# A change to a kernel

A Trainium2 kernel in raw Bass. Each change is traced through the code before it is run; then its result is given, and at the end why.

## The inputs

From the reference program:

~~~python
kernel_name = 'mk_adj_resnorm_d4_adj_64_d46c98'
~~~

The reference program's inputs, by name, type and shape:

~~~text
x: float32 [3327, 64]
adj: float32 [3327, 3327]
L0_gnn_W: float32 [64, 128]
L1_gnn_weight: float32 [64, 64]
L1_gnn_bias: float32 [64]
L2_gnn_W: float32 [128, 64]
L2_gnn_b: float32 [64]
L3_gnn_weight: float32 [64, 64]
L3_gnn_bias: float32 [64]
~~~

## The kernel

This version passes the check below. Parts that the changes do not touch are left out, as marked.

~~~python
import concourse.bass as bass
from concourse import mybir
from contextlib import ExitStack
import numpy as np
P = 128
N = 3327
NT = (N + P - 1) // P
NPAD = NT * P
C = 64
CA = C + 1
CW = 4
W = CW * P
CHUNKS = [(t, min(CW, NT - t)) for t in range(0, NT, CW)]
NC = len(CHUNKS)
NQ = NT // 2
SPLIT = 3
MAX_NEIGH = 100
LN_EPS = 1e-5
MIN_NORM = 1e-15
TANH_CLIP = 1.0 - 1e-05
LN_FLOOR = 1e-18
OFF_ID, OFF_TRI = 0, P
(OFF_W0X, OFF_W0N, OFF_W2X, OFF_W2N, OFF_B1, OFF_B2, OFF_B3, OFF_W1, OFF_W3,
 NPAR) = (2 * P + i * C for i in range(10))
KG = C + 2
DVE_Q = (3, 7, 11)
POOL_Q = tuple(q for q in range(NQ) if q not in DVE_Q)
RING = 8
MK = 5
MR = 2 * MK
WR = 4
def adj_resnorm_program(nc, adjT, xin, xTin, params, out):
    f32, bf16 = mybir.dt.float32, mybir.dt.bfloat16
    u8, i16 = mybir.dt.uint8, mybir.dt.int16
    ALU, ACT, AX = mybir.AluOpType, mybir.ActivationFunctionType, mybir.AxisListType.X
    PAIRS = [(A, J, min(nt, J - I0 + 1), min(nt, J - I0)) for A, (I0, nt) in enumerate(CHUNKS) for J in range(I0, NT)]
    NP_ = len(PAIRS)
    FIRST = [min(k for k, p in enumerate(PAIRS) if p[0] == A) for A in range(NC)]
    LAST = [max(k for k, p in enumerate(PAIRS) if p[0] == A) for A in range(NC)]
    MIRRORS = [sum(1 for p in PAIRS[:k + 1] if p[3]) for k in range(NP_)]
    FLUSH = [(A, max(t, I0 + 1), min(t + CW, NT)) for A, (I0, _) in enumerate(CHUNKS) for t in range(I0, NT, CW)]
    FLUSH_AT = [max(k for k, p in enumerate(PAIRS) if p[0] == A and p[1] < hi) for A, lo, hi in FLUSH]
    FLUSH_OF = {(p[0], p[1]): min(f for f in range(len(FLUSH)) if FLUSH_AT[f] >= k) for k, p in enumerate(PAIRS)}
    SIDE = [(FLUSH_AT[f] + 4, 0, f) for f in range(len(FLUSH))]
    for A in range(NC):
        turns = (4, 5, 6, 8, 9, 10, 11) if A < NC - 3 else (4, 4, 5, 5, 5, 6, 7)
        SIDE += [(LAST[A] + turn, 1 + i, A) for i, turn in enumerate(turns)]
        if A + 1 < NC:
            SIDE += [(FIRST[A] + 1 + i, 8 + i, A + 1) for i in range(3)]
    SIDE.sort()
    LOOP = NP_ + 3
    def side_work(s, steps):
        for turn, step, c in SIDE:
            if step in steps and (turn == s or (s == LOOP - 1 and turn > s)):
                steps[step](c)
    LOADS = [("c", c, q) for c in range(NC) for q in range(NQ)]
# ... lines 57 to 61 left out
    for n, (kind, k, _) in enumerate(LOADS):
        count[n % RING] += 32 if kind == "p" and PAIRS[k][3] else 16
        ARRIVE.append(count[n % RING])
    HUSE = [("m", 0), ("m", 1)]
    for s in range(LOOP):
        if 0 <= s - 2 < NP_ and PAIRS[s - 2][3]:
            HUSE.append(("h", s - 2))
        side_work(s, {9: lambda A: HUSE.extend([("m", 2 * A), ("m", 2 * A + 1)])})
    HB = {use: 6 + i % 2 for i, use in enumerate(HUSE)}
    ctx = ExitStack()
    with ctx:
        def sb(name, shape, dt=f32):
            return ctx.enter_context(nc.sbuf_tensor(name, shape, dt))
        def sem(name):
            return ctx.enter_context(nc.semaphore(name))
        def wait(eng, s, v):
            if v > 0:
                eng.wait_ge(s, v)
        par = sb("par", [P, NPAR])
        XA = sb("XA", [P, NT, CA])
        XB = sb("XB", [P, NT, CA])
        w8 = sb("w8", [P, NT, NPAD], u8)
        ring = sb("ring", [P, RING, 2 * W])
        gramM = sb("gramM", [KG, NPAD])
        gramX = sb("gramX", [P, 2, 2, W])
        mirror = sb("mirror", [P, NPAD])
        scratch = sb("scratch", [P, 15, W])
        pb = sb("pb", [P, 2 * CW * C + 2 * CW * KG + CW * CA])
        tri = sb("tri", [P, P], bf16)
        neg = sb("neg", [P, P], bf16)
        s3 = (mirror[:, 0:NT * SPLIT * C // 2].bitcast(bf16)
              .rearrange("p (t s c) -> p t s c", s=SPLIT, c=C))
        small = sb("small", [P, 16, NT])
        cst = sb("cst", [P, 4])
        one = cst[:, 3:4]
        PS = ctx.enter_context(nc.psum_tensor("PS", [P, 8, W], f32))
        ident = par[:, OFF_ID:OFF_ID + P]
        b_all = lambda off, nt: par[:, off:off + C].unsqueeze(1).to_broadcast([P, nt, C])
        deg, dcl, rdeg0, rdeg2, x2, Bv, coef, Bc, n2, nrm, mean, var, std, rstd, sdot, Av = (
            small[:, i, :] for i in range(16))
        d2b = [scratch[:, i, :] for i in (0, 1)]
        rb = [scratch[:, i, :] for i in (2, 3, 4)]
        tb = d2b
        lpb = [scratch[:, i, :] for i in (5, 6)]
        lmb = [scratch[:, i, :] for i in (7, 8)]
        hb = [scratch[:, i, :] for i in (9, 10)]
        kdb = [scratch[:, i, :] for i in (11, 12)]
        ktb = [scratch[:, i, :] for i in (13, 14)]
        maskb = [scratch[:, i, :].bitcast(bf16).rearrange("p (j w) -> p j w", j=2) for i in (0, 1, 2, 11, 12)]
        runb = [scratch[:, (3, 4, 5, 6, 13)[i // 2], (i % 2) * W // 2:(i % 2 + 1) * W // 2].bitcast(bf16) for i in range(MR)]
        sum_pool = [gramX[:, i, :, :].rearrange("p a w -> p (a w)") for i in (0, 1)]
        sum_dve = [scratch[:, i:i + 2, :].rearrange("p a w -> p (a w)") for i in (7, 9)]
        WB = NT * P // 2
        wide = [scratch[:, :, :].rearrange("p a w -> p (a w)")[:, i * WB:(i + 1) * WB].bitcast(i16)
# ... lines 116 to 118 left out
        accT = mirror[:, NPAD - W:NPAD]
        yb = pb[:, 0:CW * C].rearrange("p (t c) -> p t c", c=C)
        sq = pb[:, CW * C:2 * CW * C].rearrange("p (t c) -> p t c", c=C)
        rf = pb[:, 2 * CW * C:2 * CW * C + 2 * CW * KG].rearrange("p (t a c) -> p t a c", a=2, c=KG)
        pv = pb[:, 2 * CW * C + 2 * CW * KG:].rearrange("p (t c) -> p t c", c=CA)
        sqall = scratch[:, :, :].rearrange("p a w -> p (a w)")[:, 0:NT * C].rearrange("p (t c) -> p t c", c=C)
        s_par, s_x, s_xTin, s_out = sem("s_par"), sem("s_x"), sem("s_xTin"), sem("s_out")
        s_ld = [sem(f"s_ld{i}") for i in range(RING)]
        s_cst = sem("s_cst")
        s_dve, s_act = sem("s_dve"), sem("s_act")
        s_mask, s_run, s_odd, s_w8, s_cnt, s_sumd, s_sump, s_sum, s_xT2, s_xT2c = (
            sem("s_" + n) for n in ("mask", "run", "odd", "w8", "cnt", "sumd", "sump", "sum", "xT2", "xT2c"))
        S_ = {st: {n: sem(f"{n}{st}") for n in ("grp", "accT", "z", "var", "std", "feat", "new", "xT", "xTc",
                                                 "sup")} for st in (0, 2)}
        s_d2, s_D, s_relu, s_v, s_r, s_a, s_l, s_L, s_h, s_hT, s_kd, s_kt, s_agg = (
            sem("q_" + n) for n in ("d2", "D", "relu", "v", "r", "a", "l", "L", "h", "hT", "kd", "kt", "agg"))
        s_mT, s_mc, s_rf, s_t, s_lv, s_go1, s_fl = (sem("q_" + n) for n in ("mT", "mc", "rf", "t", "lv", "go1", "fl"))
# ... lines 136 to 139 left out
        def bc(ap, nt, c=C):
            return ap.unsqueeze(2).to_broadcast([P, nt, c])
        slot = lambda n: ring[:, n % RING, :]
        WACT = [I for I in range(NT) if I % 3 == 2]
        WDVE = [I for I in range(NT) if I % 3 != 2]
        G3 = CHUNKS
        def summed(g):
            c, q = divmod(g, NQ)
            if q in POOL_Q:
                return s_sump, c * (len(POOL_Q) - 1) + max(POOL_Q.index(q), 1)
            return s_sumd, c * len(DVE_Q) + DVE_Q.index(q) + 1
# ... lines 151 to 188 left out
        def arrived(eng, n):
            wait(eng, s_ld[n % RING], ARRIVE[n])
        def tiles():
            for c in range(NC):
                for u in range(NT):
                    yield c * NT + u, c, u, NT - 1 - u
        @block.gpsimd
        def _(pool):
# ... lines 197 to 201 left out
            for c in range(NC):
# ... lines 203 to 208 left out
                for q in POOL_Q[1:]:
                    arrived(pool, c * NQ + q)
                    nc.gpsimd.tensor_tensor(sums, load(0) if q == 1 else sums, load(q), ALU.add).then_inc(s_sump, 1)
                    wait(pool, *summed(c * NQ + q))
            for s in range(NP_ + 3):
                k = s - 1
                if 0 <= k < NP_:
                    w = PAIRS[k][2] * P
                    wait(pool, s_l, k + 1)
                    nc.gpsimd.tensor_tensor(lpb[k % 2][:, 0:w], lpb[k % 2][:, 0:w], lmb[k % 2][:, 0:w],
                                       ALU.subtract).then_inc(s_L, 1)
                k = s - 2
                if 0 <= k < NP_:
                    w = PAIRS[k][2] * P
                    wait(pool, s_h, k + 1)
                    arrived(pool, L1_BASE + k)
                    wait(pool, s_agg, k - 1)
# ... lines 226 to 228 left out
        def _(dve):
            chain = [0]
            def link(ins):
                chain[0] += 1
                ins.then_inc(s_dve, 1)
                dve.wait_ge(s_dve, chain[0])
            v = nc.vector
            def centre(y, lo, hi):
                link(v.reduce_sum(mean[:, lo:hi], y, AX))
                link(v.tensor_scalar(mean[:, lo:hi], mean[:, lo:hi], 1.0 / C, None, ALU.mult))
                return v.tensor_tensor(y, y, bc(mean[:, lo:hi], hi - lo), ALU.subtract)
            def norm_first(y, s, lo, hi, done):
                link(centre(y, lo, hi))
                link(v.tensor_tensor(s, y, y, ALU.mult))
                v.reduce_sum(var[:, lo:hi], s, AX).then_inc(done, 1)
            def norm_last(y, dst, lo, hi):
                link(v.reciprocal(rstd[:, lo:hi], std[:, lo:hi]))
                return v.tensor_tensor(dst, y, bc(rstd[:, lo:hi], hi - lo), ALU.mult)
            def column_sums(c):
                w = 2 * CHUNKS[c][1] * P
                wait(dve, s_sumd, (c + 1) * len(DVE_Q))
                wait(dve, s_sump, (c + 1) * (len(POOL_Q) - 1))
                v.tensor_tensor(sum_dve[c % 2][:, 0:w], sum_dve[c % 2][:, 0:w], sum_pool[c % 2][:, 0:w], ALU.add).then_inc(s_sum, 1)
            def post_b(st, c):
                I0, nt = CHUNKS[c]
                hi = I0 + nt
                q = S_[st]
                X = XA[:, I0:hi, 0:C]
                y, s = yb[:, 0:nt, :], sq[:, 0:nt, :]
                z = PS[:, 6, 0:nt * 2 * C].rearrange("p (t a c) -> p t a c", a=2, c=C)
                wait(dve, q["z"], c + 1)
                if st == 0:
                    link(v.tensor_copy(deg[:, I0:hi], PS[:, 5, 0:nt]))
                    link(v.tensor_scalar(rdeg0[:, I0:hi], deg[:, I0:hi], 1.0, None, ALU.add))
                    link(v.tensor_scalar(rdeg2[:, I0:hi], rdeg0[:, I0:hi], 1.0, None, ALU.max))
                    link(v.reciprocal(rdeg0[:, I0:hi], rdeg0[:, I0:hi]))
                    link(v.reciprocal(rdeg2[:, I0:hi], rdeg2[:, I0:hi]))
                    link(v.tensor_tensor(y, z[:, :, 0, :], bc(rdeg0[:, I0:hi], nt), ALU.mult))
                    link(v.tensor_tensor(y, z[:, :, 1, :], y, ALU.add))
                    link(v.tensor_tensor(y, y, X, ALU.add))
                else:
                    link(v.tensor_tensor(y, z[:, :, 0, :], bc(rdeg2[:, I0:hi], nt), ALU.mult))
                    link(v.tensor_tensor(y, z[:, :, 1, :], y, ALU.add))
                    link(v.tensor_tensor(y, y, b_all(OFF_B2, nt), ALU.add))
                    link(v.tensor_scalar(y, y, 0.0, None, ALU.max))
                    link(v.tensor_tensor(s, y, y, ALU.mult))
                    v.reduce_sum(n2[:, I0:hi], s, AX).then_inc(s_n2, 1)
                    wait(dve, s_nrm, 1 + c + 1)
                    link(v.tensor_scalar(nrm[:, I0:hi], nrm[:, I0:hi], 1e-12, None, ALU.max))
                    link(v.reciprocal(nrm[:, I0:hi], nrm[:, I0:hi]))
                    link(v.tensor_tensor(y, y, bc(nrm[:, I0:hi], nt), ALU.mult))
                    link(v.tensor_tensor(y, y, X, ALU.add))
                centre(y, I0, hi).then_inc(q["var"], 1)
            def post_c(st, c):
                I0, nt = CHUNKS[c]
                hi = I0 + nt
                q = S_[st]
                y, s = yb[:, 0:nt, :], sq[:, 0:nt, :]
                new = XB[:, I0:hi, 0:C]
                wait(dve, q["std"], c + 1)
                norm_last(y, new, I0, hi).then_inc(q["feat"], 1)
            def support(c):
                I0, nt = CHUNKS[c]
                wait(dve, S_[2]["sup"], c + 1)
                z = PS[:, 4, 0:nt * C].rearrange("p (t c) -> p t c", c=C)
                y, s = yb[:, 0:nt, :], sq[:, 0:nt, :]
                sc = float(2 ** (127 - MAX_NEIGH))
                link(v.tensor_scalar(y, z, sc, None, ALU.mult))
                link(v.tensor_copy(s3[:, I0:I0 + nt, 0, :], y))
                link(v.tensor_tensor(s, y, s3[:, I0:I0 + nt, 0, :], ALU.subtract))
                link(v.tensor_copy(s3[:, I0:I0 + nt, 1, :], s))
                v.tensor_tensor(s3[:, I0:I0 + nt, 2, :], s, s3[:, I0:I0 + nt, 1, :],
                                ALU.subtract).then_inc(s_x1, 1)
            v.memset(rf[:, :, 0, C + 1:KG], 1.0)
            v.memset(mirror[C:2 * C, 0:P], 0.0)
            wait(dve, s_par, 16)
            v.tensor_copy(tri[:, :], par[:, OFF_TRI:OFF_TRI + P]).then_inc(s_cst, 1)
            def hooks(st, c, q):
                if c < 0:
                    return
                if q == 3 and st == 0:
                    column_sums(c)
                if q == 6:
                    post_b(st, c)
                if q == 8:
                    post_c(st, c)
                if q == 10 and st == 2:
                    support(c)
            def mask(g):
                if g >= NC * NQ:
                    return
                c, q = divmod(g, NQ)
                w = CHUNKS[c][1] * P
                arrived(dve, g)
                wait(dve, s_cnt, 2 * (g - MK) + 2)
                v.tensor_scalar(maskb[g % MK][:, :, 0:w],
                                slot(g).rearrange("p (j w) -> p j w", j=2)[:, :, 0:w],
                                0.0, None, ALU.not_equal).then_inc(s_mask, 1)
            NG = NC * NQ
# ... lines 328 to 357 left out
            wait(dve, S_[0]["new"], NC)
            link(v.tensor_scalar(dcl[:, :], deg[:, :], 1e-8, None, ALU.max))
            link(v.reciprocal(dcl[:, :], dcl[:, :]))
            link(v.tensor_scalar(Bv[:, :], x2[:, :], -1.0, 1.0, ALU.mult, ALU.add))
            link(v.tensor_scalar(coef[:, :], Bv[:, :], MIN_NORM, 0.5, ALU.max, ALU.mult))
            link(v.tensor_tensor(coef[:, :], coef[:, :], dcl[:, :], ALU.mult))
            v.tensor_tensor(Bc[:, :], Bv[:, :], coef[:, :], ALU.mult).then_inc(s_go1, 1)
            def gram_rows(A):
                I0, nt = CHUNKS[A]
                x2c = x2[:, I0:I0 + nt].unsqueeze(2)
                wait(dve, S_[0]["xT"], NC)
                wait(dve, s_mT, 2 * A)
                for a in (0, 1):
                    v.tensor_copy(rf[:, 0:nt, a, 0:C], XB[:, I0:I0 + nt, 0:C])
                    v.tensor_copy(rf[:, 0:nt, a, C + a:C + a + 1], x2c)
                    last = v.memset(rf[:, 0:nt, a, C + 1 - a:C + 2 - a], 1.0)
                last.then_inc(s_rf, 1)
            def flush(f):
                A, lo, hi = FLUSH[f]
                if lo >= hi:
                    return
                wait(dve, s_agg, FLUSH_AT[f] + 1)
                wait(dve, s_fl, f)
                src = PS[C:2 * C, 2 + f % 2, (lo % CW) * P:(lo % CW + hi - lo) * P]
                dst = mirror[C:2 * C, lo * P:hi * P]
                if A == 0:
                    v.tensor_copy(dst, src).then_inc(s_fl, 1)
                else:
                    v.tensor_tensor(dst, src, dst, ALU.add).then_inc(s_fl, 1)
            def aggregate(A):
                lo, nt = CHUNKS[A]
                hi = lo + nt
                X = XB[:, lo:hi, 0:C]
                rows = PS[:, A % 2, 0:nt * P].rearrange("p (t a c) -> p t a c", a=2, c=C)
                V, U = pv[:, 0:nt, 0:C], pv[:, 0:nt, C:CA]
# ... lines 393 to 405 left out
            def tangent(A):
                lo, nt = CHUNKS[A]
                hi = lo + nt
                z = PS[:, A % 2, 0:nt * C].rearrange("p (t c) -> p t c", c=C)
                wait(dve, s_pz, A + 1)
                link(v.tensor_tensor(XA[:, lo:hi, 0:C], z, b_all(OFF_B1, nt), ALU.add))
                link(v.tensor_tensor(yb[:, 0:nt, :], XA[:, lo:hi, 0:C], XA[:, lo:hi, 0:C], ALU.mult))
                link(v.reduce_sum(n2[:, lo:hi], yb[:, 0:nt, :], AX))
                v.memset(sdot[:, lo:hi], 0.0).then_inc(s_pzr, 1)
            steps = {0: flush, 3: aggregate, 7: tangent, 8: gram_rows}
            gram_rows(0)
            for s in range(LOOP):
                k = s - 1
                if 0 <= k < NP_:
                    w = PAIRS[k][2] * P
                    wait(dve, s_r, k + 1)
                    v.tensor_tensor(tb[k % 2][:, 0:w], d2b[k % 2][:, 0:w], rb[k % 3][:, 0:w], ALU.mult).then_inc(s_t, 1)
                    wait(dve, s_t, k + 1)
                    v.tensor_scalar(tb[k % 2][:, 0:w], tb[k % 2][:, 0:w], TANH_CLIP, None, ALU.min).then_inc(s_a, 1)
                k = s
                if k < NP_:
                    w = PAIRS[k][2] * P
                    wait(dve, s_D, k + 1)
                    wait(dve, s_relu, k + 1)
                    v.scalar_tensor_tensor(rb[k % 3][:, 0:w], PS[:, 4, 0:w], MIN_NORM, d2b[k % 2][:, 0:w],
                                           ALU.max, ALU.mult).then_inc(s_v, 1)
                k = s - 2
                if 0 <= k < NP_:
                    w = PAIRS[k][2] * P
                    wait(dve, s_L, k + 1)
                    wait(dve, s_kd, k - 1)
                    wait(dve, s_hT, MIRRORS[k - 2] if k >= 2 else 0)
                    v.tensor_tensor(hb[k % 2][:, 0:w], lpb[k % 2][:, 0:w], rb[k % 3][:, 0:w], ALU.mult).then_inc(s_h, 1)
                k = s - 3
                if 0 <= k < NP_ and PAIRS[k][3]:
                    wm = PAIRS[k][3] * P
                    wait(dve, s_hT, MIRRORS[k])
# ... lines 443 to 447 left out
            Y = XA[:, :, 0:C]
# ... lines 449 to 460 left out
            def widen(I):
                wait(dve, s_l3, I - WR + 1)
                v.tensor_scalar(wide[I % WR], w8[:, :, I * P:(I + 1) * P], float(P), None,
                                ALU.mult).then_inc(s_wdv, 1)
# ... lines 465 to 489 left out
        def _(act):
            a = nc.scalar
            def copy_accT(st, c):
                nt = CHUNKS[c][1]
                wait(act, S_[st]["grp"], (c + 1) * NQ)
                wait(act, S_[st]["z"], c)
                a.copy(accT[:, 0:nt * P], PS[:, c % 2, 0:nt * P]).then_inc(S_[st]["accT"], 1)
            def deviation(lo, hi, ready, n, done):
                wait(act, ready, n)
                a.activation(std[:, lo:hi], var[:, lo:hi], ACT.Sqrt, bias=cst[:, 0:1], scale=1.0 / C).then_inc(done, 1)
            act_chain = [0]
            def link(ins):
                act_chain[0] += 1
                ins.then_inc(s_act, 1)
                act.wait_ge(s_act, act_chain[0])
            def squares(y, dst, lo, hi):
                for i in range(hi - lo):
                    last = a.activation(sq[:, i, :], y[:, i, :], ACT.Square, accum_out=dst[:, lo + i:lo + i + 1])
                link(last)
            def norm_std(st, c):
                I0, nt = CHUNKS[c]
                if st == 2:
                    wait(act, s_n2, c + 1)
                    a.activation(nrm[:, I0:I0 + nt], n2[:, I0:I0 + nt], ACT.Sqrt).then_inc(s_nrm, 1)
                wait(act, S_[st]["var"], c + 1)
                squares(yb, var, I0, I0 + nt)
                deviation(I0, I0 + nt, S_[st]["var"], c + 1, S_[st]["std"])
            def features(c):
                I0, nt = CHUNKS[c]
                hi = I0 + nt
                wait(act, S_[0]["feat"], c + 1)
                squares(XB[:, I0:hi, 0:C], x2, I0, hi)
                wait(act, S_[0]["xT"], c)
                a.activation(XB[:, I0:hi, C:CA], x2[:, I0:hi].unsqueeze(2), ACT.Identity, bias=1.0)
                a.copy(rf[:, 0:nt, 0, C:C + 1], x2[:, I0:hi].unsqueeze(2))
                a.mul(rf[:, 0:nt, 0, 0:C], XB[:, I0:hi, 0:C], -2.0).then_inc(S_[0]["new"], 1)
            def copy_xT(st, c):
                I0, nt = CHUNKS[c]
                wait(act, S_[st]["xT"], c + 1)
                rows = KG if st == 0 else C
                a.copy(gramM[0:rows, I0 * P:(I0 + nt) * P], PS[0:rows, 7, 0:nt * P]).then_inc(S_[st]["xTc"], 1)
            def hooks(st, c, u):
                if c < 0:
                    return
                if u == 3:
                    copy_accT(st, c)
                if u == 15:
                    norm_std(st, c)
                if u == 18 and st == 0:
                    features(c)
                if u == 22:
                    copy_xT(st, c)
# ... lines 542 to 549 left out
                hooks(0, NC - 1, u)
            def moving_copy(A):
                nt = CHUNKS[A][1]
                for a_ in (0, 1):
                    use = 2 * A + a_
                    wait(act, s_mT, use + 1)
                    wait(act, s_D, FIRST[A - 1] if A >= 2 else 0)
                    a.copy(gramX[0:KG, A % 2, a_, 0:nt * P], PS[0:KG, HB[("m", use)], 0:nt * P]).then_inc(s_mc, 1)
            def acc_copy(A):
                lo, nt = CHUNKS[A]
                wait(act, s_agg, LAST[A] + 1)
                a.copy(mirror[0:C, lo * P:(lo + nt) * P], PS[0:C, A % 2, 0:nt * P]).then_inc(s_pacc, 1)
            def agg_copy(A):
                lo, nt = CHUNKS[A]
                wait(act, s_pT, A + 1)
                a.copy(mirror[0:C, lo * P:(lo + nt) * P], PS[0:C, A % 2, 0:nt * P]).then_inc(s_pTc, 1)
# ... lines 566 to 568 left out
            for s in range(LOOP):
                k = s
                if k < NP_:
                    w = PAIRS[k][2] * P
                    wait(act, s_d2, k + 1)
                    wait(act, s_l, k - 1)
                    a.activation(d2b[k % 2][:, 0:w], PS[:, 5, 0:w], ACT.Relu).then_inc(s_relu, 1)
                k = s - 1
                if 0 <= k < NP_:
                    w = PAIRS[k][2] * P
                    wait(act, s_a, k + 1)
                    wait(act, s_h, k - 1)
                    a.activation(lpb[k % 2][:, 0:w], tb[k % 2][:, 0:w], ACT.Ln, bias=1.0)
                    a.activation(lmb[k % 2][:, 0:w], tb[k % 2][:, 0:w], ACT.Ln, bias=1.0, scale=-1.0).then_inc(s_l, 1)
                k = s
                if k < NP_:
                    w = PAIRS[k][2] * P
                    wait(act, s_v, k + 1)
                    a.activation(rb[k % 3][:, 0:w], rb[k % 3][:, 0:w], ACT.Ln, bias=cst[:, 1:2]).then_inc(s_lv, 1)
                    wait(act, s_lv, k + 1)
                    a.activation(rb[k % 3][:, 0:w], rb[k % 3][:, 0:w], ACT.Exp, scale=-0.5).then_inc(s_r, 1)
                side_work(s, steps)
            wait(act, s_pzr, NC)
            a.activation(nrm[:, :], n2[:, :], ACT.Sqrt).then_inc(s_nrm, 1)
            wait(act, s_v1, 1)
            a.activation(sdot[:, :], nrm[:, :], ACT.Tanh).then_inc(s_th, 1)
            deviation(0, NT, s_v1, 2, s_sd1)
            def widen(I):
                wait(act, s_l3, I - WR + 1)
                a.activation(wide[I % WR], w8[:, :, I * P:(I + 1) * P], ACT.Copy, scale=float(P)).then_inc(s_wac, 1)
# ... lines 599 to 617 left out
        def _(pe):
            T = nc.tensor
            def project(st, c):
                I0, nt = CHUNKS[c]
                WX, WN = (OFF_W0X, OFF_W0N) if st == 0 else (OFF_W2X, OFF_W2N)
# ... lines 623 to 642 left out
            def x_transposes(st, c):
                I0, nt = CHUNKS[c]
                wait(pe, S_[st]["new" if st == 0 else "feat"], c + 1)
                wait(pe, S_[st]["xTc"], c)
                for i in range(nt):
                    src = rf[:, i, 0, :] if st == 0 else XB[:, I0 + i, 0:C]
                    rows = KG if st == 0 else C
                    last = T.transpose(PS[0:rows, 7, i * P:(i + 1) * P], src, ident)
                last.then_inc(S_[st]["xT"], 1)
            def supports(c):
                I0, nt = CHUNKS[c]
                wait(pe, S_[2]["xTc"], c + 1)
                wait(pe, s_x1, 1 + c)
                for i in range(nt):
                    t = I0 + i
                    last = T.matmul(PS[:, 4, i * C:(i + 1) * C], gramM[0:C, t * P:(t + 1) * P],
                                    par[0:C, OFF_W3:OFF_W3 + C], start=True, stop=True)
                last.then_inc(S_[2]["sup"], 1)
            def hooks(st, c, q):
                if c < 0:
                    return
                if q == 4:
                    project(st, c)
                if q == 10:
                    x_transposes(st, c)
                if q == 11 and st == 2:
                    supports(c)
            def stream(st, base):
                sems = S_[st]
                for g in range(NC * NQ):
                    c, q = divmod(g, NQ)
                    w = CHUNKS[c][1] * P
                    J0 = NT - 2 - 2 * q
                    arrived(pe, base + g)
                    if q == 0:
                        wait(pe, sems["accT"], c - 1)
                    for half, jj in ((0, 1), (1, 0)):
                        last = T.matmul(PS[half * C:(half + 1) * C, c % 2, 0:w], XA[:, J0 + jj, 0:C],
                                        slot(base + g)[:, jj * W:jj * W + w], start=(q == 0), stop=(q == NQ - 1),
                                        skip_group_check=True)
                    last.then_inc(sems["grp"], 1)
                    for u in (2 * q, 2 * q + 1) if st == 0 else ():
                        t, jj = c * NT + u, 1 - u % 2
                        bank = PS[:, 2 + t % 3, 0:w]
                        wait(pe, s_mask, g + 1)
                        wait(pe, s_w8, t - 2)
                        last = T.matmul(bank, tri[:, :], maskb[g % MK][:, jj, 0:w], start=True, stop=(u == 0))
                        if u == 1:
                            last = T.matmul(bank, neg[:, :], maskb[g % MK][:, 1, 0:w], start=False, stop=True)
                        elif u > 1:
                            wait(pe, s_run, g if u % 2 == 0 else g + 1)
                            last = T.matmul(bank, neg[:, :], runb[t % MR][:, 0:w], start=False, stop=True)
                        last.then_inc(s_cnt, 1)
                    if st == 2 and g % 2 == 1 and g // 2 < NC:
                        own_transposes(g // 2)
                    hooks(st, c - 1, q)
                for q in range(NQ):
                    hooks(st, NC - 1, q)
            def own_transposes(c):
                I0, nt = CHUNKS[c]
                wait(pe, s_xT2c, c)
                for i in range(nt):
                    last = T.transpose(PS[0:C, 7, i * P:(i + 1) * P], XA[:, I0 + i, 0:C], ident)
                last.then_inc(s_xT2, 1)
# ... lines 707 to 710 left out
            def moving_transposes(A):
                nt = CHUNKS[A][1]
                wait(pe, s_rf, A + 1)
                for a_ in (0, 1):
                    release(("m", 2 * A + a_))
                    for i in range(nt):
                        last = T.transpose(PS[0:KG, HB[("m", 2 * A + a_)], i * P:(i + 1) * P], rf[:, i, a_, :], ident)
                    last.then_inc(s_mT, 1)
            def release(use):
                n = HUSE.index(use)
                if n >= 2:
                    kind, i = HUSE[n - 2]
                    if kind == "m":
                        wait(pe, s_mc, i + 1)
                    else:
                        wait(pe, s_kt, MIRRORS[i])
            def gram(k):
                A, J, nb, _ = PAIRS[k]
                w = nb * P
                G = gramM[:, J * P:(J + 1) * P]
                wait(pe, s_mc, 2 * A + 2)
                wait(pe, s_relu, k)
                T.matmul(PS[:, 5, 0:w], G, gramX[0:KG, A % 2, 1, 0:w], start=True, stop=True).then_inc(s_d2, 1)
                wait(pe, s_v, k)
                T.matmul(PS[:, 4, 0:w], G, gramX[0:KG, A % 2, 0, 0:w], start=True, stop=True).then_inc(s_D, 1)
            def sum_rows(A):
                lo, nt = CHUNKS[A]
                wait(pe, s_pacc, A + 1)
                wait(pe, s_fl, max(f for f in range(len(FLUSH)) if FLUSH[f][0] <= A and FLUSH[f][1] < lo + nt) + 1)
                for i in range(nt):
                    last = T.transpose(PS[:, A % 2, i * P:(i + 1) * P], mirror[:, (lo + i) * P:(lo + i + 1) * P], ident)
                last.then_inc(s_prow, 1)
            def agg_transposes(A):
                wait(pe, s_pagg, A + 1)
                for i in range(CHUNKS[A][1]):
                    last = T.transpose(PS[0:C, A % 2, i * P:(i + 1) * P], sq[:, i, :], ident)
                last.then_inc(s_pT, 1)
            def agg_project(A):
                lo, nt = CHUNKS[A]
                wait(pe, s_pTc, A + 1)
                for i in range(nt):
                    last = T.matmul(PS[:, A % 2, i * C:(i + 1) * C], mirror[0:C, (lo + i) * P:(lo + i + 1) * P],
                                    par[0:C, OFF_W1:OFF_W1 + C], start=True, stop=True)
                last.then_inc(s_pz, 1)
            steps = {2: sum_rows, 4: agg_transposes, 6: agg_project, 9: moving_transposes}
            wait(pe, S_[0]["xTc"], NC)
            wait(pe, s_w8, NC * NT)
            wait(pe, s_go1, 1)
            moving_transposes(0)
            gram(0)
            for s in range(LOOP):
                if s + 1 < NP_:
                    gram(s + 1)
                k = s - 2
                if 0 <= k < NP_:
                    wait(pe, s_h, k + 1)
                    if PAIRS[k][3]:
                        release(("h", k))
                        for i in range(PAIRS[k][3]):
                            last = T.transpose(PS[:, HB[("h", k)], i * P:(i + 1) * P], hb[k % 2][:, i * P:(i + 1) * P], ident)
                        last.then_inc(s_hT, 1)
                k = s - 3
                if 0 <= k < NP_:
                    A, J, nb, nm = PAIRS[k]
                    I0 = CHUNKS[A][0]
# ... lines 776 to 787 left out
                                            ktb[k % 2][:, i * P:(i + 1) * P], start=(J == FLUSH[f][1] and i == 0),
                                            stop=(i == nm - 1), skip_group_check=True)
                    last.then_inc(s_agg, 1)
                side_work(s, steps)
            wait(pe, s_x1, 1)
            stream(2, L2_BASE)
            wait(pe, s_x1, 1 + NC)
# ... lines 795 to 808 left out
_INPUTS = ("adjT", "xin", "xT", "params")
def kernel(x, adj, L0_gnn_W, L1_gnn_weight, L1_gnn_bias, L2_gnn_W, L2_gnn_b, L3_gnn_weight, L3_gnn_bias):
# ... lines 811 to 816 left out
    rows = lambda b: np.broadcast_to(np.asarray(b), (P, C))
# ... lines 818 to 823 left out
    xT = np.ascontiguousarray(np.pad(np.asarray(x), ((0, pad), (0, 0))).T)
    arrays = {"adjT": adjT, "xin": xin, "xT": xT, "params": params}
    nc = bacc.Bacc("TRN2", target_bir_lowering=False, num_devices=1)
    args = [nc.dram_tensor(n, arrays[n].shape, mybir.dt.float32, kind="ExternalInput").ap() for n in _INPUTS]
    out = nc.dram_tensor("out", (P, NT, C), mybir.dt.float32, kind="ExternalOutput").ap()
# ... lines 829 to 833 left out
~~~

## The check

Each version is built for the chip and then run in the instruction-level simulator with its race detector on. The run must end, and the outputs must be finite and agree with the reference within bounds. A version can fail by a data race, a semaphore race, a deadlock, NaN or inf, wrong values, a read of memory that it has not written, or a refusal by the build. The simulator fills memory that was never written with NaN and refuses most reads of bytes that still belong to an earlier tile.

## Change 1, to the kernel above

~~~diff
--- before.py
+++ after.py
@@ -23,6 +23,9 @@
 (OFF_W0X, OFF_W0N, OFF_W2X, OFF_W2N, OFF_B1, OFF_B2, OFF_B3, OFF_W1, OFF_W3,
  NPAR) = (2 * P + i * C for i in range(10))
 KG = C + 2
+BP = 96
+NBP = SPLIT * SPLIT
+KR = BP + NBP
 DVE_Q = (3, 7, 11)
 POOL_Q = tuple(q for q in range(NQ) if q not in DVE_Q)
 RING = 8
@@ -41,14 +44,14 @@
     FLUSH = [(A, max(t, I0 + 1), min(t + CW, NT)) for A, (I0, _) in enumerate(CHUNKS) for t in range(I0, NT, CW)]
     FLUSH_AT = [max(k for k, p in enumerate(PAIRS) if p[0] == A and p[1] < hi) for A, lo, hi in FLUSH]
     FLUSH_OF = {(p[0], p[1]): min(f for f in range(len(FLUSH)) if FLUSH_AT[f] >= k) for k, p in enumerate(PAIRS)}
-    SIDE = [(FLUSH_AT[f] + 4, 0, f) for f in range(len(FLUSH))]
+    SIDE = [(FLUSH_AT[f] + 6, 0, f) for f in range(len(FLUSH))]
     for A in range(NC):
-        turns = (4, 5, 6, 8, 9, 10, 11) if A < NC - 3 else (4, 4, 5, 5, 5, 6, 7)
+        turns = (6, 7, 8, 10, 11, 12, 13) if A < NC - 3 else (6, 6, 7, 7, 7, 8, 9)
         SIDE += [(LAST[A] + turn, 1 + i, A) for i, turn in enumerate(turns)]
         if A + 1 < NC:
             SIDE += [(FIRST[A] + 1 + i, 8 + i, A + 1) for i in range(3)]
     SIDE.sort()
-    LOOP = NP_ + 3
+    LOOP = NP_ + 5
     def side_work(s, steps):
         for turn, step, c in SIDE:
             if step in steps and (turn == s or (s == LOOP - 1 and turn > s)):
@@ -62,11 +65,11 @@
     for n, (kind, k, _) in enumerate(LOADS):
         count[n % RING] += 32 if kind == "p" and PAIRS[k][3] else 16
         ARRIVE.append(count[n % RING])
-    HUSE = [("m", 0), ("m", 1)]
+    HUSE = [("m", 0)]
     for s in range(LOOP):
-        if 0 <= s - 2 < NP_ and PAIRS[s - 2][3]:
-            HUSE.append(("h", s - 2))
-        side_work(s, {9: lambda A: HUSE.extend([("m", 2 * A), ("m", 2 * A + 1)])})
+        if 0 <= s - 4 < NP_ and PAIRS[s - 4][3]:
+            HUSE.append(("h", s - 4))
+        side_work(s, {9: lambda A: HUSE.append(("m", A))})
     HB = {use: 6 + i % 2 for i, use in enumerate(HUSE)}
     ctx = ExitStack()
     with ctx:
@@ -82,11 +85,12 @@
         XB = sb("XB", [P, NT, CA])
         w8 = sb("w8", [P, NT, NPAD], u8)
         ring = sb("ring", [P, RING, 2 * W])
-        gramM = sb("gramM", [KG, NPAD])
-        gramX = sb("gramX", [P, 2, 2, W])
+        gramM = sb("gramM", [P, NPAD])
+        gramX = sb("gramX", [P, 2, W])
         mirror = sb("mirror", [P, NPAD])
-        scratch = sb("scratch", [P, 15, W])
-        pb = sb("pb", [P, 2 * CW * C + 2 * CW * KG + CW * CA])
+        scratch = sb("scratch", [P, 17, W])
+        pb = sb("pb", [P, 2 * CW * C + 2 * CW * KR + CW * CA])
+        parts = sb("parts", [P, SPLIT, NT], bf16)
         tri = sb("tri", [P, P], bf16)
         neg = sb("neg", [P, P], bf16)
         s3 = (mirror[:, 0:NT * SPLIT * C // 2].bitcast(bf16)
@@ -99,8 +103,10 @@
         b_all = lambda off, nt: par[:, off:off + C].unsqueeze(1).to_broadcast([P, nt, C])
         deg, dcl, rdeg0, rdeg2, x2, Bv, coef, Bc, n2, nrm, mean, var, std, rstd, sdot, Av = (
             small[:, i, :] for i in range(16))
-        d2b = [scratch[:, i, :] for i in (0, 1)]
-        rb = [scratch[:, i, :] for i in (2, 3, 4)]
+        factor = lambda J: gramM[BP:KR, J * P:J * P + P // 2].bitcast(bf16)
+        factorX = lambda A, w: gramX[BP:KR, A % 2, 0:w // 2].bitcast(bf16)
+        d2b = [scratch[:, i, :] for i in (0, 1, 15)]
+        rb = [scratch[:, i, :] for i in (2, 3, 4, 16)]
         tb = d2b
         lpb = [scratch[:, i, :] for i in (5, 6)]
         lmb = [scratch[:, i, :] for i in (7, 8)]
@@ -109,7 +115,7 @@
         ktb = [scratch[:, i, :] for i in (13, 14)]
         maskb = [scratch[:, i, :].bitcast(bf16).rearrange("p (j w) -> p j w", j=2) for i in (0, 1, 2, 11, 12)]
         runb = [scratch[:, (3, 4, 5, 6, 13)[i // 2], (i % 2) * W // 2:(i % 2 + 1) * W // 2].bitcast(bf16) for i in range(MR)]
-        sum_pool = [gramX[:, i, :, :].rearrange("p a w -> p (a w)") for i in (0, 1)]
+        sum_pool = [b.rearrange("p a w -> p (a w)") for b in (gramX[:, :, :], scratch[:, 15:17, :])]
         sum_dve = [scratch[:, i:i + 2, :].rearrange("p a w -> p (a w)") for i in (7, 9)]
         WB = NT * P // 2
         wide = [scratch[:, :, :].rearrange("p a w -> p (a w)")[:, i * WB:(i + 1) * WB].bitcast(i16)
@@ -119,8 +125,8 @@
         accT = mirror[:, NPAD - W:NPAD]
         yb = pb[:, 0:CW * C].rearrange("p (t c) -> p t c", c=C)
         sq = pb[:, CW * C:2 * CW * C].rearrange("p (t c) -> p t c", c=C)
-        rf = pb[:, 2 * CW * C:2 * CW * C + 2 * CW * KG].rearrange("p (t a c) -> p t a c", a=2, c=KG)
-        pv = pb[:, 2 * CW * C + 2 * CW * KG:].rearrange("p (t c) -> p t c", c=CA)
+        rf = pb[:, 2 * CW * C:2 * CW * C + 2 * CW * KR].rearrange("p (t a c) -> p t a c", a=2, c=KR)
+        pv = pb[:, 2 * CW * C + 2 * CW * KR:].rearrange("p (t c) -> p t c", c=CA)
         sqall = scratch[:, :, :].rearrange("p a w -> p (a w)")[:, 0:NT * C].rearrange("p (t c) -> p t c", c=C)
         s_par, s_x, s_xTin, s_out = sem("s_par"), sem("s_x"), sem("s_xTin"), sem("s_out")
         s_ld = [sem(f"s_ld{i}") for i in range(RING)]
@@ -128,7 +134,7 @@
         s_dve, s_act = sem("s_dve"), sem("s_act")
         s_mask, s_run, s_odd, s_w8, s_cnt, s_sumd, s_sump, s_sum, s_xT2, s_xT2c = (
             sem("s_" + n) for n in ("mask", "run", "odd", "w8", "cnt", "sumd", "sump", "sum", "xT2", "xT2c"))
-        S_ = {st: {n: sem(f"{n}{st}") for n in ("grp", "accT", "z", "var", "std", "feat", "new", "xT", "xTc",
+        S_ = {st: {n: sem(f"{n}{st}") for n in ("grp", "accT", "z", "var", "std", "feat", "x2", "fac", "new", "xT", "xTc",
                                                  "sup")} for st in (0, 2)}
         s_d2, s_D, s_relu, s_v, s_r, s_a, s_l, s_L, s_h, s_hT, s_kd, s_kt, s_agg = (
             sem("q_" + n) for n in ("d2", "D", "relu", "v", "r", "a", "l", "L", "h", "hT", "kd", "kt", "agg"))
@@ -211,13 +217,13 @@
                     nc.gpsimd.tensor_tensor(sums, load(0) if q == 1 else sums, load(q), ALU.add).then_inc(s_sump, 1)
                     wait(pool, *summed(c * NQ + q))
             for s in range(NP_ + 3):
-                k = s - 1
+                k = s - 2
                 if 0 <= k < NP_:
                     w = PAIRS[k][2] * P
                     wait(pool, s_l, k + 1)
                     nc.gpsimd.tensor_tensor(lpb[k % 2][:, 0:w], lpb[k % 2][:, 0:w], lmb[k % 2][:, 0:w],
                                        ALU.subtract).then_inc(s_L, 1)
-                k = s - 2
+                k = s - 3
                 if 0 <= k < NP_:
                     w = PAIRS[k][2] * P
                     wait(pool, s_h, k + 1)
@@ -287,6 +293,21 @@
                 new = XB[:, I0:hi, 0:C]
                 wait(dve, q["std"], c + 1)
                 norm_last(y, new, I0, hi).then_inc(q["feat"], 1)
+            def factor_parts(c):
+                I0, nt = CHUNKS[c]
+                hi = I0 + nt
+                B, r = Bv[:, I0:hi], Av[:, I0:hi]
+                wait(dve, S_[0]["x2"], c + 1)
+                link(v.tensor_scalar(B, x2[:, I0:hi], -1.0, 1.0, ALU.mult, ALU.add))
+                link(v.tensor_copy(parts[:, 0, I0:hi], B))
+                link(v.tensor_tensor(r, B, parts[:, 0, I0:hi], ALU.subtract))
+                link(v.tensor_copy(parts[:, 1, I0:hi], r))
+                link(v.tensor_tensor(parts[:, 2, I0:hi], r, parts[:, 1, I0:hi], ALU.subtract))
+                wait(dve, S_[0]["xT"], c)
+                for i in range(SPLIT):
+                    o = BP + SPLIT * i
+                    last = v.tensor_copy(rf[:, 0:nt, 0, o:o + SPLIT], bc(parts[:, i, I0:hi], nt, SPLIT))
+                last.then_inc(S_[0]["fac"], 1)
             def support(c):
                 I0, nt = CHUNKS[c]
                 wait(dve, S_[2]["sup"], c + 1)
@@ -299,7 +320,9 @@
                 link(v.tensor_copy(s3[:, I0:I0 + nt, 1, :], s))
                 v.tensor_tensor(s3[:, I0:I0 + nt, 2, :], s, s3[:, I0:I0 + nt, 1, :],
                                 ALU.subtract).then_inc(s_x1, 1)
+            link(v.memset(rf[:, :, :, :], 0.0))
             v.memset(rf[:, :, 0, C + 1:KG], 1.0)
+            v.memset(rf[:, :, 1, C:C + 1], 1.0)
             v.memset(mirror[C:2 * C, 0:P], 0.0)
             wait(dve, s_par, 16)
             v.tensor_copy(tri[:, :], par[:, OFF_TRI:OFF_TRI + P]).then_inc(s_cst, 1)
@@ -312,6 +335,8 @@
                     post_b(st, c)
                 if q == 8:
                     post_c(st, c)
+                if q == 10 and st == 0:
+                    factor_parts(c)
                 if q == 10 and st == 2:
                     support(c)
             def mask(g):
@@ -358,19 +383,18 @@
             wait(dve, S_[0]["new"], NC)
             link(v.tensor_scalar(dcl[:, :], deg[:, :], 1e-8, None, ALU.max))
             link(v.reciprocal(dcl[:, :], dcl[:, :]))
-            link(v.tensor_scalar(Bv[:, :], x2[:, :], -1.0, 1.0, ALU.mult, ALU.add))
             link(v.tensor_scalar(coef[:, :], Bv[:, :], MIN_NORM, 0.5, ALU.max, ALU.mult))
             link(v.tensor_tensor(coef[:, :], coef[:, :], dcl[:, :], ALU.mult))
             v.tensor_tensor(Bc[:, :], Bv[:, :], coef[:, :], ALU.mult).then_inc(s_go1, 1)
             def gram_rows(A):
                 I0, nt = CHUNKS[A]
-                x2c = x2[:, I0:I0 + nt].unsqueeze(2)
-                wait(dve, S_[0]["xT"], NC)
-                wait(dve, s_mT, 2 * A)
-                for a in (0, 1):
-                    v.tensor_copy(rf[:, 0:nt, a, 0:C], XB[:, I0:I0 + nt, 0:C])
-                    v.tensor_copy(rf[:, 0:nt, a, C + a:C + a + 1], x2c)
-                    last = v.memset(rf[:, 0:nt, a, C + 1 - a:C + 2 - a], 1.0)
+                hi = I0 + nt
+                wait(dve, s_mT, A)
+                v.tensor_copy(rf[:, 0:nt, 1, 0:C], XB[:, I0:hi, 0:C])
+                v.tensor_copy(rf[:, 0:nt, 1, C + 1:KG], x2[:, I0:hi].unsqueeze(2))
+                rows = rf[:, 0:nt, 1, BP:KR].rearrange("p t (a b) -> p t a b", b=SPLIT)
+                for i in range(SPLIT):
+                    last = v.tensor_copy(rows[:, :, :, i], bc(parts[:, i, I0:hi], nt, SPLIT))
                 last.then_inc(s_rf, 1)
             def flush(f):
                 A, lo, hi = FLUSH[f]
@@ -419,24 +443,25 @@
                 if 0 <= k < NP_:
                     w = PAIRS[k][2] * P
                     wait(dve, s_r, k + 1)
-                    v.tensor_tensor(tb[k % 2][:, 0:w], d2b[k % 2][:, 0:w], rb[k % 3][:, 0:w], ALU.mult).then_inc(s_t, 1)
+                    v.tensor_tensor(tb[k % 3][:, 0:w], d2b[k % 3][:, 0:w], rb[k % 4][:, 0:w], ALU.mult).then_inc(s_t, 1)
                     wait(dve, s_t, k + 1)
-                    v.tensor_scalar(tb[k % 2][:, 0:w], tb[k % 2][:, 0:w], TANH_CLIP, None, ALU.min).then_inc(s_a, 1)
+                    v.tensor_scalar(tb[k % 3][:, 0:w], tb[k % 3][:, 0:w], TANH_CLIP, None, ALU.min).then_inc(s_a, 1)
                 k = s
                 if k < NP_:
                     w = PAIRS[k][2] * P
                     wait(dve, s_D, k + 1)
                     wait(dve, s_relu, k + 1)
-                    v.scalar_tensor_tensor(rb[k % 3][:, 0:w], PS[:, 4, 0:w], MIN_NORM, d2b[k % 2][:, 0:w],
+                    wait(dve, s_h, k - 3)
+                    v.scalar_tensor_tensor(rb[k % 4][:, 0:w], PS[:, 4 + k % 2, 0:w], MIN_NORM, d2b[k % 3][:, 0:w],
                                            ALU.max, ALU.mult).then_inc(s_v, 1)
-                k = s - 2
+                k = s - 3
                 if 0 <= k < NP_:
                     w = PAIRS[k][2] * P
                     wait(dve, s_L, k + 1)
                     wait(dve, s_kd, k - 1)
                     wait(dve, s_hT, MIRRORS[k - 2] if k >= 2 else 0)
-                    v.tensor_tensor(hb[k % 2][:, 0:w], lpb[k % 2][:, 0:w], rb[k % 3][:, 0:w], ALU.mult).then_inc(s_h, 1)
-                k = s - 3
+                    v.tensor_tensor(hb[k % 2][:, 0:w], lpb[k % 2][:, 0:w], rb[k % 4][:, 0:w], ALU.mult).then_inc(s_h, 1)
+                k = s - 4
                 if 0 <= k < NP_ and PAIRS[k][3]:
                     wm = PAIRS[k][3] * P
                     wait(dve, s_hT, MIRRORS[k])
@@ -502,10 +527,13 @@
                 act_chain[0] += 1
                 ins.then_inc(s_act, 1)
                 act.wait_ge(s_act, act_chain[0])
-            def squares(y, dst, lo, hi):
+            def squares(y, dst, lo, hi, done=None):
                 for i in range(hi - lo):
                     last = a.activation(sq[:, i, :], y[:, i, :], ACT.Square, accum_out=dst[:, lo + i:lo + i + 1])
-                link(last)
+                if done is None:
+                    link(last)
+                else:
+                    last.then_inc(done, 1)
             def norm_std(st, c):
                 I0, nt = CHUNKS[c]
                 if st == 2:
@@ -518,7 +546,8 @@
                 I0, nt = CHUNKS[c]
                 hi = I0 + nt
                 wait(act, S_[0]["feat"], c + 1)
-                squares(XB[:, I0:hi, 0:C], x2, I0, hi)
+                squares(XB[:, I0:hi, 0:C], x2, I0, hi, S_[0]["x2"])
+                wait(act, S_[0]["x2"], c + 1)
                 wait(act, S_[0]["xT"], c)
                 a.activation(XB[:, I0:hi, C:CA], x2[:, I0:hi].unsqueeze(2), ACT.Identity, bias=1.0)
                 a.copy(rf[:, 0:nt, 0, C:C + 1], x2[:, I0:hi].unsqueeze(2))
@@ -527,6 +556,9 @@
                 I0, nt = CHUNKS[c]
                 wait(act, S_[st]["xT"], c + 1)
                 rows = KG if st == 0 else C
+                if st == 0:
+                    for i in range(nt):
+                        a.copy(factor(I0 + i), PS[BP:KR, 7, i * P:(i + 1) * P])
                 a.copy(gramM[0:rows, I0 * P:(I0 + nt) * P], PS[0:rows, 7, 0:nt * P]).then_inc(S_[st]["xTc"], 1)
             def hooks(st, c, u):
                 if c < 0:
@@ -550,11 +582,11 @@
                 hooks(0, NC - 1, u)
             def moving_copy(A):
                 nt = CHUNKS[A][1]
-                for a_ in (0, 1):
-                    use = 2 * A + a_
-                    wait(act, s_mT, use + 1)
-                    wait(act, s_D, FIRST[A - 1] if A >= 2 else 0)
-                    a.copy(gramX[0:KG, A % 2, a_, 0:nt * P], PS[0:KG, HB[("m", use)], 0:nt * P]).then_inc(s_mc, 1)
+                wait(act, s_mT, A + 1)
+                wait(act, s_D, FIRST[A - 1] if A >= 2 else 0)
+                bank = HB[("m", A)]
+                a.copy(gramX[0:KG, A % 2, 0:nt * P], PS[0:KG, bank, 0:nt * P])
+                a.copy(factorX(A, nt * P), PS[BP:KR, bank, 0:nt * P]).then_inc(s_mc, 1)
             def acc_copy(A):
                 lo, nt = CHUNKS[A]
                 wait(act, s_agg, LAST[A] + 1)
@@ -571,22 +603,22 @@
                 if k < NP_:
                     w = PAIRS[k][2] * P
                     wait(act, s_d2, k + 1)
-                    wait(act, s_l, k - 1)
-                    a.activation(d2b[k % 2][:, 0:w], PS[:, 5, 0:w], ACT.Relu).then_inc(s_relu, 1)
-                k = s - 1
+                    wait(act, s_l, k - 2)
+                    a.activation(d2b[k % 3][:, 0:w], PS[:, 4 + k % 2, 0:w], ACT.Relu).then_inc(s_relu, 1)
+                k = s - 2
                 if 0 <= k < NP_:
                     w = PAIRS[k][2] * P
                     wait(act, s_a, k + 1)
                     wait(act, s_h, k - 1)
-                    a.activation(lpb[k % 2][:, 0:w], tb[k % 2][:, 0:w], ACT.Ln, bias=1.0)
-                    a.activation(lmb[k % 2][:, 0:w], tb[k % 2][:, 0:w], ACT.Ln, bias=1.0, scale=-1.0).then_inc(s_l, 1)
+                    a.activation(lpb[k % 2][:, 0:w], tb[k % 3][:, 0:w], ACT.Ln, bias=1.0)
+                    a.activation(lmb[k % 2][:, 0:w], tb[k % 3][:, 0:w], ACT.Ln, bias=1.0, scale=-1.0).then_inc(s_l, 1)
                 k = s
                 if k < NP_:
                     w = PAIRS[k][2] * P
                     wait(act, s_v, k + 1)
-                    a.activation(rb[k % 3][:, 0:w], rb[k % 3][:, 0:w], ACT.Ln, bias=cst[:, 1:2]).then_inc(s_lv, 1)
+                    a.activation(rb[k % 4][:, 0:w], rb[k % 4][:, 0:w], ACT.Ln, bias=cst[:, 1:2]).then_inc(s_lv, 1)
                     wait(act, s_lv, k + 1)
-                    a.activation(rb[k % 3][:, 0:w], rb[k % 3][:, 0:w], ACT.Exp, scale=-0.5).then_inc(s_r, 1)
+                    a.activation(rb[k % 4][:, 0:w], rb[k % 4][:, 0:w], ACT.Exp, scale=-0.5).then_inc(s_r, 1)
                 side_work(s, steps)
             wait(act, s_pzr, NC)
             a.activation(nrm[:, :], n2[:, :], ACT.Sqrt).then_inc(s_nrm, 1)
@@ -643,10 +675,12 @@
             def x_transposes(st, c):
                 I0, nt = CHUNKS[c]
                 wait(pe, S_[st]["new" if st == 0 else "feat"], c + 1)
+                if st == 0:
+                    wait(pe, S_[0]["fac"], c + 1)
                 wait(pe, S_[st]["xTc"], c)
                 for i in range(nt):
                     src = rf[:, i, 0, :] if st == 0 else XB[:, I0 + i, 0:C]
-                    rows = KG if st == 0 else C
+                    rows = KR if st == 0 else C
                     last = T.transpose(PS[0:rows, 7, i * P:(i + 1) * P], src, ident)
                 last.then_inc(S_[st]["xT"], 1)
             def supports(c):
@@ -711,11 +745,10 @@
             def moving_transposes(A):
                 nt = CHUNKS[A][1]
                 wait(pe, s_rf, A + 1)
-                for a_ in (0, 1):
-                    release(("m", 2 * A + a_))
-                    for i in range(nt):
-                        last = T.transpose(PS[0:KG, HB[("m", 2 * A + a_)], i * P:(i + 1) * P], rf[:, i, a_, :], ident)
-                    last.then_inc(s_mT, 1)
+                release(("m", A))
+                for i in range(nt):
+                    last = T.transpose(PS[0:KR, HB[("m", A)], i * P:(i + 1) * P], rf[:, i, 1, :], ident)
+                last.then_inc(s_mT, 1)
             def release(use):
                 n = HUSE.index(use)
                 if n >= 2:
@@ -724,15 +757,19 @@
                         wait(pe, s_mc, i + 1)
                     else:
                         wait(pe, s_kt, MIRRORS[i])
-            def gram(k):
+            def distances(k):
                 A, J, nb, _ = PAIRS[k]
                 w = nb * P
-                G = gramM[:, J * P:(J + 1) * P]
-                wait(pe, s_mc, 2 * A + 2)
-                wait(pe, s_relu, k)
-                T.matmul(PS[:, 5, 0:w], G, gramX[0:KG, A % 2, 1, 0:w], start=True, stop=True).then_inc(s_d2, 1)
-                wait(pe, s_v, k)
-                T.matmul(PS[:, 4, 0:w], G, gramX[0:KG, A % 2, 0, 0:w], start=True, stop=True).then_inc(s_D, 1)
+                wait(pe, s_mc, A + 1)
+                wait(pe, s_v, k - 1)
+                T.matmul(PS[:, 4 + k % 2, 0:w], gramM[0:KG, J * P:(J + 1) * P], gramX[0:KG, A % 2, 0:w],
+                         start=True, stop=False, skip_group_check=True).then_inc(s_d2, 1)
+            def denominators(k):
+                A, J, nb, _ = PAIRS[k]
+                w = nb * P
+                wait(pe, s_relu, k + 1)
+                T.matmul(PS[:, 4 + k % 2, 0:w], factor(J), factorX(A, w), start=False, stop=True,
+                         skip_group_check=True).then_inc(s_D, 1)
             def sum_rows(A):
                 lo, nt = CHUNKS[A]
                 wait(pe, s_pacc, A + 1)
@@ -757,11 +794,13 @@
             wait(pe, s_w8, NC * NT)
             wait(pe, s_go1, 1)
             moving_transposes(0)
-            gram(0)
+            distances(0)
             for s in range(LOOP):
+                if s < NP_:
+                    denominators(s)
                 if s + 1 < NP_:
-                    gram(s + 1)
-                k = s - 2
+                    distances(s + 1)
+                k = s - 4
                 if 0 <= k < NP_:
                     wait(pe, s_h, k + 1)
                     if PAIRS[k][3]:
@@ -769,7 +808,7 @@
                         for i in range(PAIRS[k][3]):
                             last = T.transpose(PS[:, HB[("h", k)], i * P:(i + 1) * P], hb[k % 2][:, i * P:(i + 1) * P], ident)
                         last.then_inc(s_hT, 1)
-                k = s - 3
+                k = s - 5
                 if 0 <= k < NP_:
                     A, J, nb, nm = PAIRS[k]
                     I0 = CHUNKS[A][0]
~~~

### Trace

1. The hunks in order:
   - Constants BP=96, NBP=9, KR=105.
   - SIDE turns move by +2. LOOP goes from NP_+3 to NP_+5.
   - HUSE holds one `("m", A)` per chunk, and "h" uses enter at s-4.
   - gramM grows to 128 partitions, gramX shrinks to [P,2,W], scratch goes to 17 slots, pb grows, `parts` is new.
   - `factor`/`factorX` are bf16 views. d2b gets 3 slots, rb gets 4, sum_pool is moved, rf gets 105 columns.
   - Semaphores x2 and fac are added.
   - Pool lags by one more turn.
   - DVE gains `factor_parts` and memsets. `gram_rows` is rewritten, and the h and kt turns move later.
   - ACT: `squares`, `features`, `copy_xT`, `moving_copy`, and the relu and Ln blocks change.
   - PE: `gram` splits into `distances` and `denominators`, alternating banks 4 and 5. Transposes go to s-4, aggregation to s-5.

2. Space. gramX loses 4096 bytes and scratch gains 4096. pb gains 2\*4\*39\*4 = 1248 and parts takes 162, so growth is about 1.4 KB. The printed buffers now sum to 3328+7020+7020+93312+32768+13824+4096+13824+34816+6448+162+512+1728+16 = 218874. The passing version is at 217464, already above the 212992 that remains with the DMA scratch reserved, so that reserve cannot be charged here. The active 229376 leaves 10 KB. Closed.

3. Algebra. The old D was 1 - 2xy + x2·y2, and d2 is x2 + y2 - 2xy. Their difference is (1-x2)(1-y2). Stationary rows 96+3a+b hold `parts[a]`: `rf[:, 0:nt, 0, o:o + SPLIT]` with o = BP+3i. Moving rows hold `parts[b]` via `rows[:, :, :, i]`. Nine products sum to the product of the two three-part sums. The PE transpose moves fp32 values that are already bf16, so the bf16 copies lose nothing. Three bf16 parts keep about fp32 precision. Values agree.

4. Are all 105 rf columns written? `link(v.memset(rf[:, :, :, :], 0.0))` precedes the two one-column memsets and is waited on.
   - Side 0: ACT writes 0:64 and 64, column 65 stays 1, DVE writes 96:105.
   - Side 1: `gram_rows` writes 0:64, 65 and 96:105, while column 64 stays 1 from `rf[:, :, 1, C:C + 1]`.
   - Columns 66:96 are zero.

   PE waits for both new and fac at c+1, so both writers are ordered.

5. Does `factor_parts` race or stall? It waits `S_[0]["x2"], c + 1`, raised by the last Square in `features`. Intermediate results are linked. It waits xT c before overwriting side 0, so chunk c-1's transposes are finished. ACT reaches `features` at u=18 (q=9), needing feat from the DVE q=8 hook; DVE waits at q=10. PE waits fac at q=10 after issuing its q=10 matmuls, and `factor_parts` needs only the previous chunk's xT. The main stage-0 DVE and ACT loops are partly left out, so their exact hook position is unseen. No printed wait closes a cycle.

6. Does the removed xT wait in `gram_rows` matter? It now writes only side 1, while `x_transposes` reads side 0. The reader of side 1 is `moving_transposes`, guarded by `wait(dve, s_mT, A)`. XB and x2 are ready through new at NC. The removed Bv line is replaced by `factor_parts`, whose Bv writes are linked. Closed.

7. sum_pool[1] is scratch 15:17. Stage 0 uses 0–6, 7–10 and 11–13 for masks, runs and sums, so slots 15 and 16 are free. In the pair loop they become d2b[2] and rb[3], first written at k=2 and k=3. PE starts the loop only after s_go1, which DVE raises after its last `column_sums`. sum_pool[0] covers all of gramX, and `moving_copy(0)` follows s_mT, which follows DVE's s_rf. No overlap.

8. Is the split matmul legal? Operands are `factor(J)` [9,128] and `factorX` [9,w], both bf16 at partition 96. The Trainium skill's tensor-engine page allows row start 96, and 9 rows fit a 32-row tile; it also gives an xbus remark about quadrant 3, which concerns a stationary column bus selection and not the row start. Bitcasts take 64 floats to 128 bf16 and w/2 to w. ACT reads and writes 9 partitions from 96. Legal as stated.

9. Accumulation in a bank. `distances(k)` starts with start=True on 4+k%2, over all 128 output partitions. ACT's Relu reads after s_d2. `denominators(k)` waits `s_relu, k + 1` and then adds with start=False, so two row tiles never write the bank at once, which the PSUM page warns about. The same page permits a synchronised read mid-group. The next group opens in the other bank and clears only that bank's bits. `wait(pe, s_v, k - 1)` means v(k-2) has finished before that bank restarts; for k=2, v(0) is done. Banks 4 and 5 are free of stage 0 through s_w8 and s_go1. No collision.

10. Buffer rotation.
    - d2b[k%3]: relu(3) waits s_l ≥ 1, so Ln(0) has read slot 0.
    - rb[k%4]: v(4) waits s_h ≥ 1, so h(0) has read slot 0.
    - lpb/lmb: Ln(k) waits s_h ≥ k-1, i.e. h(k-2), which follows its subtract.
    - hb: h(k) waits kd(k-2) and the transposes of pair k-2.

    All slots close.

11. Deadlock, at a middle turn s.
    - PE: denominators(s) needs relu(s). ACT's relu(s) needs distances(s), issued by PE in turn s-1, and Ln(s-3), from ACT turn s-1.
    - ACT: Ln(s-2) needs a(s-2) and h(s-4), both from DVE turn s-1.
    - DVE: v(s) needs D(s) and relu(s). h(s-3) needs the subtract on Ln(s-3), from ACT turn s-1.
    - PE: the transpose of s-4 needs h(s-4), from DVE turn s-1. The aggregation of s-5 follows Pool's kd(s-5), which waits aggregation s-7.

    Every dependence points backwards or earlier in the turn. Pool's last turn NP_+2 does k = NP_-1 with s-3; PE's last turn NP_+4 does k = NP_-1 with s-5. No trip is lost.

12. HUSE order against PE: h(s-4), then side step 9, in both. `release(("m", A))` at turn s waits kt for at most pair s-5, done in DVE turn s-1. The h use two after an m waits `s_mc, i+1`, which `moving_copy` raises at turn FIRST+3, once per A. It matches s_mT counted once per A. gramX[A%2] reuse waits s_D = FIRST[A-1], so all of A-2's denominators are done.

13. Side work. Aggregation moved by 2 and flush by 2, as did every turn of steps 1–7; `LAST + 6` follows PE turn LAST+5. At the last turn NP_+4, clamped items run sorted: flush(6), then tangent(5), then chunk 6's steps in dependency order. Bank A%2 for A=4: tangent at LAST+9, next user at PE turn LAST+13. `aggregate` and the aggregation matmuls are partly left out, but relative spacing is unchanged.

14. No fault stands. The riskiest new access is the start=False matmul into a bank read mid-group; `wait(pe, s_relu, k + 1)` and `wait(pe, s_v, k - 1)` close it. Remaining doubt lies in the partition-96 operands at build time and the unseen hook positions. The forecast is a pass.

Verdict before the run: it passes the check (chance of passing: 80 in 100).

### Result

The version passed the check.

## Why change 1 passed

A near version deadlocked:

~~~text
DeadlockException: Deadlock detected!
simulate(): machine quiescent with 9 timeline(s) still parked — deadlock:
  Core 0: DVE waits for PE, PE waits for DVE.
  Core 0: DVE is stuck at I-2974 (EventSemaphore, just before kernel.py:455): q_D (Sem150) is 3 and must be >= 4. PE I-8507 (Matmult, kernel.py:771) would add 1, but comes 1 instruction after I-8506, where PE is stuck; 94 more instructions would add to it.
  Core 0: PE is stuck at I-8506 (EventSemaphore, just before kernel.py:771): q_h (Sem157) is 0 and must be >= 1. DVE I-2977 (TensorTensor, kernel.py:463) would add 1, but comes 2 instructions after I-2974, where DVE is stuck; 97 more instructions would add to it.
[cut]
~~~

From that version to this one:

~~~diff
--- before.py
+++ after.py
@@ -68,6 +68,6 @@
     HUSE = [("m", 0)]
     for s in range(LOOP):
-        if 0 <= s - 3 < NP_ and PAIRS[s - 3][3]:
-            HUSE.append(("h", s - 3))
+        if 0 <= s - 4 < NP_ and PAIRS[s - 4][3]:
+            HUSE.append(("h", s - 4))
         side_work(s, {9: lambda A: HUSE.append(("m", A))})
     HB = {use: 6 + i % 2 for i, use in enumerate(HUSE)}
@@ -797,6 +797,16 @@
             distances(0)
             for s in range(LOOP):
+                if s < NP_:
+                    denominators(s)
                 if s + 1 < NP_:
                     distances(s + 1)
+                k = s - 4
+                if 0 <= k < NP_:
+                    wait(pe, s_h, k + 1)
+                    if PAIRS[k][3]:
+                        release(("h", k))
+                        for i in range(PAIRS[k][3]):
+                            last = T.transpose(PS[:, HB[("h", k)], i * P:(i + 1) * P], hb[k % 2][:, i * P:(i + 1) * P], ident)
+                        last.then_inc(s_hT, 1)
                 k = s - 5
                 if 0 <= k < NP_:
@@ -818,14 +828,4 @@
                                             stop=(i == nm - 1), skip_group_check=True)
                     last.then_inc(s_agg, 1)
-                k = s - 3
-                if 0 <= k < NP_:
-                    wait(pe, s_h, k + 1)
-                    if PAIRS[k][3]:
-                        release(("h", k))
-                        for i in range(PAIRS[k][3]):
-                            last = T.transpose(PS[:, HB[("h", k)], i * P:(i + 1) * P], hb[k % 2][:, i * P:(i + 1) * P], ident)
-                        last.then_inc(s_hT, 1)
-                if s < NP_:
-                    denominators(s)
                 side_work(s, steps)
             wait(pe, s_x1, 1)
~~~

The easiest place to break is the order inside a PE turn against the order inside a DVE turn. The rule comes from the code and the message: an engine parked on a wait issues nothing after it, so no wait may need something that a later instruction of the same queue enables.

In DVE turn s, v(s) waits `wait(dve, s_D, k + 1)` and stands before h(s-3). In the near version, PE turn 3 reaches `wait(pe, s_h, k + 1)` with k = s - 3 = 0, and `denominators(s)` comes only after that block. h(0) is in DVE turn 3 behind v(3), and v(3) needs D(3). The message shows exactly this: q_D is 3 and must be >= 4 with DVE stuck at I-2974, while q_h is 0 and must be >= 1 with PE stuck at I-8506, one instruction before the Matmult I-8507 that would raise q_D.

The passing version issues `denominators(s)` first in the turn and transposes with `k = s - 4`. PE first waits for h(0) in turn 4, after D(3) was issued in turn 3, so v(3) and then h(0) can finish. By the code, either move alone opens this cycle (not run). The first added name, `("h", s - 4)` in HUSE, keeps the bank order in step with PE.

On a chip. No chip run of this version is shown, and a pass in the simulator leaves that open.

The trace in hindsight. The forecast was right. Step 11 decided it: it places relu(s), D(s), h(s-4) and the aggregation by turn, which is the order the near version breaks.
Step 2 is false: "27"-tile sizes such as "7020" and "93312" should be 6760 and 86528, since NT is 26. The printed buffers total 210476, not "218874", and the earlier version 209072, not "217464", so "already above the 212992" is false too, and with it "that reserve cannot be charged here"; what "leaves 10 KB" counts is 18900 bytes.
Step 13 is false three times: "next user at PE turn LAST+13" is LAST+12, and "tangent(5), then chunk 6's steps" reverses DVE's order, where aggregate(6) sorts before tangent(5); the flush clamped there is flush(27), chunk 6's only one, not "flush(6)".
The result settles, in the simulator, the partition-96 operands and the hook positions. Steps 5 and 13 rested partly on left-out lines.

To carry over. When a software pipeline's lag changes, check in each engine's turn that no wait precedes the instruction which, through the other engine's order, must run for that wait to be met; here PE's `s_h` wait against `denominators(s)`.
